# A change to a kernel

A Trainium2 kernel in raw Bass. Each change is traced through the code before it is run; then its result is given, and at the end why.

## The inputs

The reference program's inputs, by name, type and shape:

~~~text
x: float32 [4, 1024, 512]
cond_2048: float32 [4, 1024]
cond_1024: float32 [4, 512]
L0_cond_norm1_g: float32 [512]
L0_cond_norm1_b: float32 [512]
L0_cond_norm2_g: float32 [512]
L0_cond_norm2_b: float32 [512]
L0_cond_Wx: float32 [1024, 512]
L0_cond_bx: float32 [1024]
L0_cond_Wz: float32 [1024, 512]
L0_cond_bz: float32 [1024]
L0_cond_Wf: float32 [512, 1024]
L0_cond_bf: float32 [512]
L0_cond_Wada: float32 [1536, 1024]
L0_cond_bada: float32 [1536]
L0_cond_Wc1: float32 [1024, 1024]
L0_cond_bc1: float32 [1024]
L0_cond_Wc2: float32 [1024, 1024]
L0_cond_bc2: float32 [1024]
L0_cond_Wdbc1: float32 [96, 1024]
L0_cond_Wdt1: float32 [1024, 64]
L0_cond_bdt1: float32 [1024]
L0_cond_Alog1: float32 [1024, 16]
L0_cond_Dp1: float32 [1024]
L0_cond_Wdbc2: float32 [96, 1024]
L0_cond_Wdt2: float32 [1024, 64]
L0_cond_bdt2: float32 [1024]
L0_cond_Alog2: float32 [1024, 16]
L0_cond_Dp2: float32 [1024]
~~~

## The kernel

This version passes the check below. Parts that the changes do not touch are left out, as marked.

~~~python
import math
import concourse.bass as bass
from concourse import mybir
from contextlib import ExitStack
fp32 = mybir.dt.float32
ALU = mybir.AluOpType
ACT = mybir.ActivationFunctionType
B, S, D, E, N, R = 4, 1024, 512, 1024, 16, 64
P = 128
TC = 512
NC = B * S // TC
DT = D // P
ET = E // P
KE = E // P
TB = TC // P
RD = R + 2 * N
LOW = -40.0
EPS = 1e-5
PA, PBZ, PZD, PDP, PBX, NP_ = 0, N, N + 1, N + 2, N + 3, N + 4
NU = 2 * B * ET
def setup_kernel(nc, t, scratch):
    with ExitStack() as ctx:
        def sb(name, shape):
            return ctx.enter_context(nc.sbuf_tensor(name, shape, fp32))
        def sem(name):
            return ctx.enter_context(nc.semaphore(name))
        ident, par = t["ident"], t["par_sb"]
        xn2 = sb("xn2", [P, NC * TB, D])
        wada = xn2[:, 0:24, :].rearrange("p a d -> p (a d)").rearrange("p (k m) -> p k m", k=KE)
        wz = sb("wz", [P, KE, D])
        gs = sb("gs", [P, B, 2, D])
# ... lines 32 to 34 left out
        xin = sb("xin", [P, 2, TB, D])
        xsk = sb("xsk", [P, TB, D])
        wdbc = sb("wdbc", [P, 2, KE, RD])
        wproj = sb("wproj", [P, 2, DT, RD])
        dbo = sb("dbo", [RD, 2, TC])
        bfb = sb("bfb", [P, D])
# ... lines 41 to 43 left out
        cols = sb("cols", [P, 2, DT])
        bz = sb("bz", [P, KE])
        dbias = sb("dbias", [RD, 2])
# ... lines 47 to 57 stand in the diff
        wz_in = sem("wz_in")
        wct_in = [sem(f"wct_in{j}") for j in range(2)]
        id_ready, gs_out, gs_in = (sem(n) for n in ("id_ready", "gs_out", "gs_in"))
        cc_step, silu_ready, ada_mm, row_step, par_ready = (sem(n) for n in (
            "cc_step", "silu_ready", "ada_mm", "row_step", "par_ready"))
        fold_mm, wcz_ready, bcz_ready, wczt_mm, wczt_ready = (sem(n) for n in (
            "fold_mm", "wcz_ready", "bcz_ready", "wczt_mm", "wczt_ready"))
        bias_mm = sem("bias_mm")
        wcz_out = [sem(f"wcz_out{j}") for j in range(2)]
        x_in = [sem(f"x_in{j}") for j in range(2)]
# ... lines 68 to 84 stand in the diff
            def load_small():
                for n, src, m in ((0, "g1", 0), (1, "b1", 0), (2, "bada", 0), (3, "bada", 1), (6, "bada", 2)):
                    sp.dma_start(rows[:, n, :], t[src][m * D:(m + 1) * D].partition_broadcast(B)).then_inc(rows_in, 16)
# ... lines 88 to 93 left out
            def gain_round_trip():
                sp.wait_ge(row_step, 5)
                sp.dma_start(scratch["gs"], rows[:, 4:6, :]).then_inc(gs_out, 16)
                sp.dma_start(scratch["gate"], rows[:, 6, :]).then_inc(gs_out, 16)
                sp.wait_ge(gs_out, 32)
                sp.dma_start(gs[:].rearrange("p b m d -> p (b m d)"),
                             scratch["gs"].rearrange("b m d -> (b m d)").partition_broadcast(P)).then_inc(gs_in, 16)
            def store_tokens(c):
# ... lines 102 to 108 stand in the diff
            def store_projection(d, c):
                sp.wait_ge(dbo_ready[d], c + 1)
# ... lines 111 to 116 stand in the diff
                sp.dma_start(wct[:, f % 2], t["wcT"][f]).then_inc(wct_in[f % 2], 16)
                if f == 1:
                    load_small()
                if f in (1, 2):
                    half = slice((f - 1) * KE // 2, f * KE // 2)
                    sp.dma_start(wada[:, half, :], t["wadaT"][:, half, :]).then_inc(wada_in, 16)
                if f == FA + 1:
# ... lines 124 to 175 stand in the diff
            act.dma_start(wz[:], t["Wz"]).then_inc(wz_in, 16)
            nc.scalar.preload_act_table_set("natural_log_exp_and_others")
            act.wait_ge(cc_step, 1)
            nc.scalar.activation(cc[:], cc[:], ACT.Exp, scale=-1.0).then_inc(cc_step, 1)
# ... lines 180 to 184 left out
            nc.scalar.activation(par[:, :, :, PA:PA + N].rearrange("p a e n -> p (a e) n"),
                                 par[:, :, :, PA:PA + N].rearrange("p a e n -> p (a e) n"),
                                 ACT.Exp).then_inc(par_ready, 1)
            act.wait_ge(cols_in, 48)
            def transposed_tokens(c):
                for d in range(DT):
# ... lines 191 to 198 stand in the diff
                    if f >= 2:
                        act.wait_ge(wczt_mm, f - 1)
                    nc.scalar.activation(wcz[:, f % 2, :], ps[f % 2][:], ACT.Copy).then_inc(wcz_ready, 1)
                    act.wait_ge(bias_mm, f + 1)
                    bcz = par[:, f // ET, f % ET, PBZ:PBZ + 1]
                    nc.scalar.activation(bcz, ps[4][:, f:f + 1], ACT.Identity, bias=bcz).then_inc(bcz_ready, 1)
                if f >= 1:
                    act.wait_ge(wczt_mm, f)
                    if f >= 3:
                        act.wait_ge(wcz_out[(f - 1) % 2], 16 * ((f - 1) // 2))
                    nc.scalar.activation(wczt[:, (f - 1) % 2, :], ps[2 + (f - 1) % 2][:], ACT.Copy).then_inc(wczt_ready, 1)
                if f == ET:
                    nc.scalar.activation(wproj[:, 0].rearrange("p a r -> p (a r)"), ps[5][:, 0:DT * RD],
                                         ACT.Copy).then_inc(proj_ready[0], 1)
# ... lines 213 to 219 stand in the diff
                        act.wait_ge(dbo_out[0], 32 * c)
                    nc.scalar.activation(dbo[:, 0, :], ps[5][0:RD, :], ACT.Identity,
                                         bias=dbias[:, 0:1]).then_inc(dbo_ready[0], 1)
        @block.vector
        def _(dve):
# ... lines 225 to 238 left out
            nc.vector.tensor_tensor(rows[:, 4, :], rows[:, 0, :], rows[:, 3, :], ALU.mult)
            nc.vector.tensor_tensor(rows[:, 1, :], rows[:, 1, :], rows[:, 3, :], ALU.mult).then_inc(row_step, 1)
            dve.wait_ge(row_step, 3)
            nc.vector.tensor_tensor(rows[:, 5, :], rows[:, 1, :], rows[:, 2, :], ALU.add).then_inc(row_step, 1)
# ... lines 243 to 249 stand in the diff
                            dve.wait_ge(x_in[k], 16 * (b + 1))
                        if half == 1:
                            dve.wait_ge(x1_ready, TB * c + j + 1)
                        nc.vector.bn_stats(st[:, j, :], xin[:, k, j, :]).then_inc(stats_step, 1)
                    dve.wait_ge(stats_step, 16 * c + 8 * half + TB)
                    nc.vector.memset(pad[:], 0.0)
# ... lines 256 to 282 stand in the diff
            dve.wait_ge(proj_ready[1], 2)
            dve.wait_ge(bcz_ready, NF)
# ... lines 285 to 291 stand in the diff
                nc.vector.tensor_scalar(dbo[:, 1, :], ps[c % 2][0:RD, :], dbias[:, 1:2], None,
                                        ALU.add).then_inc(dbo_ready[1], 1)
        @block.tensor
        def _(pe):
# ... lines 296 to 340 left out
            for f in range(NF + 1):
# ... lines 342 to 347 left out
                for k in range(KE):
                    if f < NF:
                        last = nc.tensor.matmul(ps[f % 2][:], wct[:, f % 2, k, :], wz[:, k, :],
# ... lines 351 to 357 stand in the diff
                if f == FA:
                    pe.wait_ge(row_step, 5)
                if f == 0:
                    pe.wait_ge(fold_in, 48)
                if f < NF:
                    for k in range(KE):
# ... lines 364 to 370 stand in the diff
                    if c >= 1:
                        pe.wait_ge(dbo_ready[0], c)
# ... lines 373 to 381 stand in the diff
               8: (10, 0), 9: (10, 1), 10: (12, 0), 11: (12, 1), 12: (14, 0), 13: (14, 1)}
SEQ = ET * N
HR = 4
DR = 3
BR = 3
KD = R + N + 1
# ... lines 388 to 391 left out
POOLED = [q for q in range(NU * N) if kind(q) != "A"]
# ... lines 393 to 396 left out
def ssm_kernel(nc, t, scratch):
    with ExitStack() as ctx:
        def sb(name, shape):
            return ctx.enter_context(nc.sbuf_tensor(name, shape, fp32))
        def sem(name):
# ... lines 402 to 444 stand in the diff
        def wtile(k):
            return k % (2 * ET)
        def pair(k):
            return k // (2 * ET) * ET + k % ET
        def half(h):
            return slice(h * TC, (h + 1) * TC)
# ... lines 451 to 455 left out
            return k // (2 * ET) * ET + (ET - 1 if backward(k) else k % ET - 1)
        def z_step(k):
# ... lines 458 to 463 stand in the diff
            else:
# ... lines 465 to 491 left out
        def wait_loaded(eng, i):
            if i == TAIL - 1:
                eng.wait_ge(last_in, 48)
            else:
                eng.wait_ge(yp_in, 48 * (i + 1))
        @block.sync
        def _(sp):
            def load_weights(k):
# ... lines 500 to 505 stand in the diff
            def load_tokens(b, h):
                sp.dma_start(xn[:, h], scratch["xn"][2 * b + h]).then_inc(xn_in[h], 16)
            def load_b(i):
                q = POOLED[i]
                g = q // SEQ
                sp.dma_start(bst[:, i % BR, :],
                             scratch["bc"][g % 2, g // 2, q % N, :].partition_broadcast(P)).then_inc(b_in[i % BR], 16)
# ... lines 513 to 515 left out
            def load_gate(b):
                sp.dma_start(gateb[:], scratch["gate"][b].partition_broadcast(P)).then_inc(gate_in, 16)
# ... lines 518 to 527 left out
                sp.dma_start(skip_tile(i), scratch["xs"][i // TB, :, i % TB, :]).then_inc(landed, 16)
# ... lines 529 to 532 left out
            def store_gated(k):
                sp.wait_ge(gated, 2 * pair(k) + 2)
                sp.dma_start(scratch["yg"][k // (2 * ET), k % ET], ybuf[:]).then_inc(yg_out, 16)
# ... lines 536 to 538 left out
            def load_last_gated(e):
# ... lines 540 to 554 stand in the diff
                block_before = projection_of(k - 1) if k > 0 else None
                for c in range(N):
                    q = N * k + c
                    if kind(q) != "A" and before("VP", q) + BR < len(POOLED):
                        i = before("VP", q)
                        sp.wait_ge(pool_b, i + 1)
                        load_b(i + BR)
# ... lines 562 to 569 stand in the diff
                    if c == 0 and backward(k) and e == ET - 1 and k + 1 < NU:
                        for h in range(2):
                            sp.wait_ge(z_mm, 2 * k + h + 1)
                            load_tokens(b + 1, h)
# ... lines 574 to 593 left out
                        sp.dma_start(skip_tile(TAIL + c - ET), scratch["xs"][NC - 2 + (c - ET) // TB, :, c % TB, :]).then_inc(rest_in, 16)
# ... lines 595 to 639 left out
        def _(pe):
            def delta_product(k):
                pe.wait_ge(unit_in[k % 2], 32 * (k // 2 + 1))
                pe.wait_ge(dl_in, 48 * (k // ET + 1))
# ... lines 644 to 649 stand in the diff
                        pe.wait_ge(dut_ready, 2 * k - 1 + h)
                    nc.tensor.matmul(mb[h][:], wdt[:, k % 2, :], dl[:, half(h)], start=True, stop=True).then_inc(dps_mm, 1)
            def z_part(k, h, ks):
                if 0 in ks:
# ... lines 654 to 663 stand in the diff
            def mx_part(k, h, ks):
                if 0 in ks:
                    pe.wait_ge(wx_in, 16 * (mx_index(k) + 1))
                    pe.wait_ge(dut_ready, 2 * (k + 1) + h + 1)
                for i in ks:
                    last = nc.tensor.matmul(mb[h][:], wx[:, i * P:(i + 1) * P], xn[:, h, i, :],
                                            start=(i == 0), stop=(i == DT - 1))
                if DT - 1 in ks:
                    last.then_inc(mx_mm, 1)
            def skip_terms(k):
# ... lines 674 to 679 stand in the diff
                last.then_inc(ud_mm, 1)
# ... lines 681 to 687 left out
            def turn_inflow(q):
# ... lines 689 to 691 left out
                for j in range(ET):
                    last = nc.tensor.matmul(slot[q % 2][:, j * P:(j + 1) * P], abuf[:, a % 2, j * P:(j + 1) * P],
# ... lines 694 to 708 stand in the diff
                                            du[:, k % 2, (TB * h + j) * P:(TB * h + j + 1) * P], ident[:],
                                            start=True, stop=True, is_transpose=True)
                last.then_inc(dut_mm, 1)
            def transpose_y(k):
                pe.wait_ge(y_read, k + 1)
                pe.wait_ge(yf_in, 16 * (pair(k) + 1))
                for h in range(2):
# ... lines 716 to 724 left out
                    for j in range(TB):
                        nc.tensor.matmul(bank[:, j * P:(j + 1) * P], yrd[:, (TB * h + j) * P:(TB * h + j + 1) * P],
                                         ident[:], start=(j == 0), stop=False, is_transpose=True, skip_group_check=True)
                    for j in range(TB):
                        last = nc.tensor.matmul(bank[:, j * P:(j + 1) * P], ybuf[:, (TB * h + j) * P:(TB * h + j + 1) * P],
# ... lines 730 to 735 stand in the diff
                    pe.wait_ge(wf_in, 16)
                for e in es:
                    last = nc.tensor.matmul(bank[:], yp_tile(i)[:, e, :], wf[:, e, :], start=(e == 0), stop=(e == ET - 1))
                if ET - 1 in es:
                    last.then_inc(proj_mm, 1)
            def project_last(i, es):
# ... lines 742 to 757 left out
                for e in es:
                    last = nc.tensor.matmul(tail_bank(i), gated_tile(e)[:, j * P:(j + 1) * P], wf[:, e, :],
                                            start=(e == 0), stop=(e == ET - 1))
                if ET - 1 in es:
# ... lines 762 to 770 stand in the diff
                e, zs = k % ET, z_step(k)
                new_b = (k + 1) % ET == 0
                for c in range(N):
# ... lines 774 to 780 left out
                    if q >= 3:
# ... lines 782 to 787 stand in the diff
                        transpose_y(k - 1)
                    if k + 1 < NU:
                        if zs <= c < zs + 4:
                            z_part(k + 1, (c - zs) // 2, range((c - zs) % 2 * 2, (c - zs) % 2 * 2 + 2))
                        if c == zs + 4 and new_b:
                            turn_b((k + 1) // ET)
                        if c == (zs + 5 if new_b else zs + 4):
                            turn_du(k + 1, 0)
                        if c == zs + 6:
# ... lines 797 to 802 stand in the diff
                    if k == NU - 1 and c == 1:
                        pe.wait_ge(dut_ready, 2 * NU)
                    if k == NU - 1 and 1 <= c <= 4:
                        project(projection_of(k), mb[1], range(2 * (c - 1), 2 * c))
# ... lines 807 to 822 left out
        def _(act):
# ... lines 824 to 834 left out
            def softplus_end(k):
                act.wait_ge(soft_step, 3 * k + 3)
                nc.scalar.activation(soft[:], soft[:], ACT.Ln, bias=1.0).then_inc(soft_ready, 1)
            def skip_half(k, h):
                f = wtile(k)
# ... lines 840 to 846 stand in the diff
                act.wait_ge(mx_mm, i + 1)
                nc.scalar.activation(soft[:, half(h)], mb[h][:], ACT.Relu,
                                     bias=par[:, 0, k % ET, PBX:PBX + 1]).then_inc(sig_step, 1)
# ... lines 850 to 863 left out
            def scale_half(q, h):
# ... lines 865 to 869 left out
                for j in range(TB * h, TB * h + TB):
                    last = nc.scalar.activation(abuf[:, a % 2, j * P:(j + 1) * P], dut[:, j * P:(j + 1) * P],
                                                ACT.Copy, scale=bt[:, g % 2, j, n:n + 1])
# ... lines 873 to 890 stand in the diff
                f, zs = wtile(k), z_step(k)
                new_b = (k + 1) % ET == 0
                for c in range(N):
# ... lines 894 to 899 left out
                        decays = dec[:]
# ... lines 901 to 906 stand in the diff
                    if c in SCALE_STEPS:
# ... lines 908 to 913 stand in the diff
                        if c == 4:
# ... lines 915 to 926 left out
                        sigmoid_half(k, 0)
# ... lines 928 to 934 stand in the diff
                pool.wait_ge(b_in[i % BR], 16 * (i // BR + 1))
                pool.wait_ge(du_ready, 2 * k + 2)
                if i >= DR:
                    pool.wait_ge(scanned, POOLED[i - DR] + 1)
# ... lines 939 to 973 left out
        def _(dve):
# ... lines 975 to 981 left out
            def inflow_half(k, h):
                f = wtile(k)
                dve.wait_ge(ud_ready, 2 * k + h + 1)
                dve.wait_ge(delta_ready, 2 * k + h + 1)
# ... lines 986 to 992 stand in the diff
                dve.wait_ge(sig_ready, 2 * mx_index(k) + h + 1)
# ... lines 994 to 1061 left out
def build(nc, t):
    with ExitStack() as ctx:
        scratch = {
            "gs": nc.dram_tensor("gs_s", (B, 2, D), fp32).ap(),
            "gate": nc.dram_tensor("gate_s", (B, D), fp32).ap(),
            "wz": nc.dram_tensor("wz_s", (2 * ET, P, D), fp32).ap(),
            "xn": nc.dram_tensor("xn_s", (NC, P, DT, TC), fp32).ap(),
            "dl": nc.dram_tensor("dl_s", (2, NC, R, TC), fp32).ap(),
            "bc": nc.dram_tensor("bc_s", (2, B, 2 * N, S), fp32).ap(),
            "xs": nc.dram_tensor("xs_s", (NC, P, TB, D), fp32).ap(),
# ... lines 1072 to 1080 stand in the diff
    import numpy as np
    import concourse.bacc as bacc
# ... lines 1083 to 1087 left out
    xc = x.reshape(NC, TB, P, D).transpose(0, 2, 1, 3)
    par = np.concatenate([np.concatenate([
        tiles(a[f"Alog{d}"]),
        *(tiles(a[n].reshape(E, 1)) for n in (f"bc{d}", f"bc{d}", f"Dp{d}", "bx"))], axis=2)[:, None]
        for d in (1, 2)], axis=1)
# ... lines 1093 to 1119 left out
~~~

## The check

Each version is built for the chip and then run in the instruction-level simulator with its race detector on. The run must end, and the outputs must be finite and agree with the reference within bounds. A version can fail by a data race, a semaphore race, a deadlock, NaN or inf, wrong values, a read of memory that it has not written, or a refusal by the build. The simulator fills memory that was never written with NaN and refuses most reads of bytes that still belong to an earlier tile. The race detector takes semaphore waits and drains, with what follows from them, as order. Queue order serves between TensorE's matmuls and transposes, except in the row-tile case below; on another engine it does not order a compute instruction's write after an earlier compute instruction's read, whatever the distance. It also counts as data races, when nothing orders them, two engines on one PSUM bank and 32-partition quadrant, reads included; two matmuls from different row tiles of one tiling mode into one bank and quadrant; and two Pool instructions in which different Q7 cores both read or both write the same 16 partitions, the cores being counted from each operand's start partition. A wait on an engine's compute instruction covers its earlier compute instructions. Most reads of SBUF or PSUM bytes last written under another tensor's name are refused, padding included.

## Change 1, to the kernel above

~~~diff
--- before.py
+++ after.py
@@ -47,11 +47,10 @@
         st = sb("st", [P, TB, 6])
         mv = sb("mv", [P, TB, 2])
         ve = sb("ve", [P, TB])
-        rs = sb("rs", [P, TB])
+        rs = sb("rs", [P, 2, TB])
+        off = sb("off", [P, TB])
         mhalf = sb("mhalf", [P, TB])
         pad = sb("pad", [P, 1])
-        gain = sb("gain", [P, D])
-        shift = sb("shift", [P, D])
         ps = [ctx.enter_context(nc.psum_tensor(f"ps{i}", [P, TC], fp32)) for i in range(8)]
         c_in, wada_in, rows_in, fold_in, cols_in = (sem(n) for n in
                                                     ("c_in", "wada_in", "rows_in", "fold_in", "cols_in"))
@@ -68,17 +67,22 @@
         stats_step, ve_ready, rs_ready, gain_ready, n1_ready, x1_ready, xsk_ready, n2_ready, xsk_out = (
             sem(n) for n in ("stats_step", "ve_ready", "rs_ready", "gain_ready", "n1_ready", "x1_ready",
                              "xsk_ready", "n2_ready", "xsk_out"))
+        off_ready, wproj_out = sem("off_ready"), sem("wproj_out")
+        unit_in, xn_in, dl_in, b_in, ones_ready = (t[n] for n in ("unit_in", "xn_in", "dl_in", "b_in", "ones_ready"))
+        wz0, wdt, dl, bst, xn0 = (t[n] for n in ("wzs", "wdt", "dl", "bst", "xn0"))
         xnt_mm, xnt_ready = sem("xnt_mm"), sem("xnt_ready")
         dbc_mm, dbo_ready, proj_ready = ([sem(f"{n}{d}") for d in range(2)] for n in (
             "dbc_mm", "dbo_ready", "proj_ready"))
         xnt_out = sem("xnt_out")
+        xnt_first = [sem(f"xnt_first{c}") for c in range(2)]
         dbo_out = [sem(f"dbo_out{j}") for j in range(2)]
         block = ctx.enter_context(nc.Block())
         def xn_tile(c, d):
             return xn2[:, TB * c:TB * (c + 1), d * P:(d + 1) * P]
         NF = 2 * ET
-        FA = 3
-        FX = NF + 1 - NC
+        FA = 2
+        FX = 8
+        FN = FX - 1
         @block.sync
         def _(sp):
             sp.dma_start(ct[:], t["cT"]).then_inc(c_in, 16)
@@ -102,7 +106,7 @@
                 sp.wait_ge(xnt_ready, DT * (c + 1))
                 for d in range(DT):
                     sp.dma_start(scratch["xn"][c, :, d, :].rearrange("p (j t) -> p j t", j=TB),
-                                 xn_tile(c, d)).then_inc(xnt_out, 16)
+                                 xn_tile(c, d)).then_inc(xnt_first[c] if c < 2 else xnt_out, 16)
             def store_folded(g):
                 sp.wait_ge(wczt_ready, g + 1)
                 sp.dma_start(scratch["wz"][g], wczt[:, g % 2, :]).then_inc(wcz_out[g % 2], 16)
@@ -111,6 +115,19 @@
                 sp.dma_start(scratch["dl"][d, c], dbo[0:R, d, :]).then_inc(dbo_out[d], 16)
                 sp.dma_start(scratch["bc"][d, c // 2, :, c % 2 * TC:(c % 2 + 1) * TC],
                              dbo[R:RD, d, :]).then_inc(dbo_out[d], 16)
+            def load_first_units():
+                for k in range(2):
+                    sp.wait_ge(wcz_out[k], 16)
+                    sp.dma_start(wz0[:, k, :], scratch["wz"][k]).then_inc(unit_in[k], 16)
+                    sp.dma_start(wdt[:, k, :], t["wdtT"][k]).then_inc(unit_in[k], 16)
+            def load_first_products():
+                sp.wait_ge(dbo_out[0], 64)
+                sp.wait_ge(ones_ready, 1)
+                for h in range(2):
+                    sp.dma_start(dl[0:R, h * TC:(h + 1) * TC], scratch["dl"][0, h]).then_inc(dl_in, 16)
+                sp.dma_start(dl[R:R + N, :], scratch["bc"][0, 0, 0:N, :]).then_inc(dl_in, 16)
+                for i in range(BR):
+                    sp.dma_start(bst[:, i, :], scratch["bc"][0, 0, POOLED[i], :].partition_broadcast(P)).then_inc(b_in[i], 16)
             for f in range(NF):
                 if f >= 2:
                     sp.wait_ge(bias_mm, f - 1)
@@ -124,52 +141,67 @@
                     gain_round_trip()
                 if f >= FX + 1:
                     store_tokens(f - FX - 1)
-                    store_projection(0, f - FX - 1)
+                    if f - FX - 1 < 2:
+                        store_projection(0, f - FX - 1)
                 if f >= 3:
                     store_folded(f - 3)
+                if f == 4:
+                    load_first_units()
+                if f == FX + 4:
+                    load_first_products()
+                    for h in range(2):
+                        sp.wait_ge(xnt_first[h], 16 * DT)
+                        sp.dma_start(xn0[:, h], scratch["xn"][h]).then_inc(xn_in[h], 16)
             store_folded(NF - 3)
             for c in range(NF - FX - 1, NC):
                 store_tokens(c)
-                store_projection(0, c)
             for g in range(NF - 2, NF):
                 store_folded(g)
-            for c in range(NC):
+            sp.wait_ge(proj_ready[1], 2)
+            sp.wait_ge(proj_ready[0], 2)
+            sp.dma_start(scratch["wproj"], wproj[:].rearrange("p a k r -> p (a k r)")).then_inc(wproj_out, 16)
+            sp.dma_start(scratch["dbias"], dbias[:]).then_inc(wproj_out, 16)
+            for c in range(2):
                 store_projection(1, c)
             for j in range(2):
                 sp.wait_ge(wcz_out[j], 16 * NF // 2)
-                sp.wait_ge(dbo_out[j], 32 * NC)
-            sp.wait_ge(xnt_out, 16 * DT * NC)
+            sp.wait_ge(dbo_out[1], 64)
+            sp.wait_ge(wproj_out, 32)
+            sp.wait_ge(xnt_out, 16 * DT * (NC - 2))
         @block.gpsimd
         def _(pool):
-            nc.gpsimd.memset(mhalf[:], -0.5)
             nc.gpsimd.memset(ident[:], 0.0).then_inc(id_ready, 1)
             pool.wait_ge(id_ready, 1)
             nc.gpsimd.affine_select(out=ident[:], in_=ident[:], compare_op=ALU.not_equal, fill=1.0, base=0,
                                     pattern=[[-1, P]], channel_multiplier=1).then_inc(id_ready, 1)
+            pool.wait_ge(id_ready, 2)
+            nc.gpsimd.memset(dl[R:KD, :], 1.0).then_inc(ones_ready, 1)
+            pool.wait_ge(ones_ready, 1)
+            nc.gpsimd.memset(mhalf[:], -0.5).then_inc(id_ready, 1)
+            pool.wait_ge(id_ready, 3)
             pool.wait_ge(wada_in, 32)
             for k in range(2):
                 pool.dma_start(xin[:, k], t["x"][k]).then_inc(x_in[k], 16)
             pool.wait_ge(gs_in, 16)
             pool.wait_ge(cols_in, 48)
-            with pool.Fori(0, NC // 2) as b:
-                for k in range(2):
-                    c = 2 * b + k
-                    for half in range(2):
-                        pool.wait_ge(ve_ready, 2 * c + half + 1)
-                        nc.gpsimd.tensor_tensor(rs[:], ve[:], mhalf[:], ALU.pow).then_inc(rs_ready, 1)
-                    pool.wait_ge(x1_ready, TB * c + TB)
-                    if k == 1:
-                        pool.wait_ge(xsk_out, 16 * c)
-                    for j in range(TB):
-                        last = nc.gpsimd.tensor_tensor(xsk[:, j, :], xin[:, k, j, :], bfb[:], ALU.add)
-                    last.then_inc(xsk_ready, 1)
-                    pool.wait_ge(xsk_ready, c + 1)
-                    pool.dma_start(scratch["xs"][c], xsk[:]).then_inc(xsk_out, 16)
+            for c in range(NC):
+                k = c % 2
+                for half in range(2):
+                    pool.wait_ge(ve_ready, 2 * c + half + 1)
+                    if half == 1 and c > 0:
+                        pool.wait_ge(n2_ready, TB * c)
+                    nc.gpsimd.tensor_tensor(rs[:, half, :], ve[:], mhalf[:], ALU.pow).then_inc(rs_ready, 1)
+                pool.wait_ge(x1_ready, TB * c + TB)
+                if c > 0:
+                    pool.wait_ge(xsk_out, 16 * c)
+                for j in range(TB):
+                    last = nc.gpsimd.tensor_tensor(xsk[:, j, :], xin[:, k, j, :], bfb[:], ALU.add)
+                last.then_inc(xsk_ready, 1)
+                pool.wait_ge(xsk_ready, c + 1)
+                pool.dma_start(scratch["xs"][c], xsk[:]).then_inc(xsk_out, 16)
+                if c + 2 < NC:
                     pool.wait_ge(n2_ready, TB * (c + 1))
                     pool.dma_start(xin[:, k], t["x"][c + 2]).then_inc(x_in[k], 16)
-                pool.wait_ge(xsk_out, 16 * c + 16)
-            for k in range(2):
-                pool.wait_ge(x_in[k], 16 * (NC // 2 + 1))
             pool.wait_ge(xsk_out, 16 * NC)
         @block.scalar
         def _(act):
@@ -191,8 +223,17 @@
                     act.wait_ge(xnt_mm, DT * c + d + 1)
                     nc.scalar.activation(xn_tile(c, d), ps[7][:].rearrange("p (j t) -> p j t", j=TB), ACT.Identity,
                                          scale=cols[:, 0, d:d + 1], bias=cols[:, 1, d:d + 1]).then_inc(xnt_ready, 1)
+            def normalised(c):
+                act.wait_ge(off_ready, c + 1)
+                if c == 0:
+                    act.wait_ge(ada_mm, 3)
+                for j in range(TB):
+                    nc.scalar.activation(xn2[:, TB * c + j, :], xin[:, c % 2, j, :], ACT.Identity, scale=rs[:, 1, j:j + 1],
+                                         bias=off[:, j:j + 1]).then_inc(n2_ready, 1)
             for f in range(NF + 1):
-                if f >= FX:
+                if FN <= f < FN + NC:
+                    normalised(f - FN)
+                if FX <= f < FX + NC:
                     transposed_tokens(f - FX)
                 if f < NF:
                     act.wait_ge(fold_mm, f + 1)
@@ -213,7 +254,7 @@
                     nc.scalar.activation(dbias[:, 0:1], ps[5][0:RD, DT * RD:DT * RD + 1],
                                          ACT.Copy).then_inc(proj_ready[0], 1)
                     act.wait_ge(proj_ready[0], 2)
-                if f >= FX:
+                if FX <= f < FX + 2:
                     c = f - FX
                     act.wait_ge(dbc_mm[0], c + 1)
                     if c >= 1:
@@ -243,7 +284,8 @@
             dve.wait_ge(ada_mm, 3)
             nc.vector.tensor_tensor(rows[:, 6, :], ps[7][0:B, :], rows[:, 6, :], ALU.add).then_inc(row_step, 1)
             dve.wait_ge(gs_in, 16)
-            def normalise(c, b, k):
+            def normalise(c):
+                b, k = c // 2, c % 2
                 for half in range(2):
                     for j in range(TB):
                         if half == 0 and j == 0:
@@ -256,27 +298,26 @@
                     for j in range(TB):
                         nc.vector.bn_aggr(mv[:, j, :], st[:, j, :]).then_inc(stats_step, 1)
                     dve.wait_ge(stats_step, 16 * c + 8 * half + 8)
+                    if c > 0 or half > 0:
+                        dve.wait_ge(rs_ready, 2 * c + half)
                     nc.vector.tensor_scalar(ve[:], mv[:, :, 1], EPS, None, ALU.add).then_inc(ve_ready, 1)
                     if half == 0:
                         for j in range(TB):
                             nc.vector.scalar_tensor_tensor(out=xin[:, k, j, :], in0=xin[:, k, j, :], scalar=mv[:, j, 0:1],
-                                                           in1=gain[:], op0=ALU.subtract, op1=ALU.mult).then_inc(n1_ready, 1)
+                                                           in1=gs[:, b, 0, :], op0=ALU.subtract, op1=ALU.mult).then_inc(n1_ready, 1)
                         dve.wait_ge(rs_ready, 2 * c + 1)
                         for j in range(TB):
                             dve.wait_ge(n1_ready, TB * c + j + 1)
-                            nc.vector.scalar_tensor_tensor(out=xin[:, k, j, :], in0=xin[:, k, j, :], scalar=rs[:, j:j + 1],
-                                                           in1=shift[:], op0=ALU.mult, op1=ALU.add).then_inc(x1_ready, 1)
+                            nc.vector.scalar_tensor_tensor(out=xin[:, k, j, :], in0=xin[:, k, j, :], scalar=rs[:, 0, j:j + 1],
+                                                           in1=gs[:, b, 1, :], op0=ALU.mult, op1=ALU.add).then_inc(x1_ready, 1)
                     else:
                         dve.wait_ge(rs_ready, 2 * c + 2)
-                        for j in range(TB):
-                            nc.vector.tensor_scalar(xn2[:, bass.ds(TB * c + j, 1), :], xin[:, k, j, :], mv[:, j, 0:1],
-                                                    rs[:, j:j + 1], ALU.subtract, ALU.mult).then_inc(n2_ready, 1)
-            with dve.Fori(0, NC // 2) as b:
-                nc.vector.tensor_copy(gain[:], gs[:, bass.ds(b, 1), 0, :])
-                nc.vector.tensor_copy(shift[:], gs[:, bass.ds(b, 1), 1, :]).then_inc(gain_ready, 1)
-                dve.wait_ge(gain_ready, b + 1)
-                for k in range(2):
-                    normalise(2 * b + k, b, k)
+                        if c > 0:
+                            dve.wait_ge(n2_ready, TB * c)
+                        nc.vector.scalar_tensor_tensor(out=off[:], in0=mv[:, :, 0], scalar=-1.0, in1=rs[:, 1, :],
+                                                       op0=ALU.mult, op1=ALU.mult).then_inc(off_ready, 1)
+            for c in range(NC):
+                normalise(c)
             dve.wait_ge(wczt_mm, NF)
             nc.vector.tensor_copy(wproj[:, 1].rearrange("p a r -> p (a r)"), ps[6][:, 0:DT * RD]).then_inc(proj_ready[1], 1)
             nc.vector.tensor_copy(dbias[:, 1:2], ps[6][0:RD, DT * RD:DT * RD + 1]).then_inc(proj_ready[1], 1)
@@ -285,7 +326,7 @@
             nc.vector.tensor_scalar(par[:, 0, :, PBX], par[:, 0, :, PBX], -LOW, None, ALU.add).then_inc(par_ready, 1)
             nc.vector.tensor_tensor(par[:, :, :, PZD], par[:, :, :, PBZ], par[:, :, :, PDP],
                                     ALU.mult).then_inc(par_ready, 1)
-            for c in range(NC):
+            for c in range(2):
                 dve.wait_ge(dbc_mm[1], c + 1)
                 if c >= 1:
                     dve.wait_ge(dbo_out[1], 32 * c)
@@ -351,7 +392,7 @@
                                                 start=(k == 0), stop=(k == KE - 1))
                         if k == KE - 1:
                             last.then_inc(fold_mm, 1)
-                    if f >= FX and k % 2 == 1:
+                    if FX <= f < FX + NC and k % 2 == 1:
                         transpose_tokens(f - FX, k // 2)
                 if f >= 1:
                     transposed(f - 1)
@@ -364,7 +405,7 @@
                         last = nc.tensor.matmul(ps[4][:, f:f + 1], wct[:, f % 2, k, :], bz[:, k:k + 1],
                                                 start=(k == 0), stop=(k == KE - 1), skip_group_check=True)
                     last.then_inc(bias_mm, 1)
-                if f >= FX:
+                if FX <= f < FX + 2:
                     c = f - FX
                     pe.wait_ge(proj_ready[0], 2)
                     pe.wait_ge(xnt_ready, DT * (c + 1))
@@ -373,9 +414,7 @@
                     project(0, c, ps[5])
             pe.wait_ge(wcz_ready, NF)
             pe.wait_ge(proj_ready[1], 2)
-            for c in range(NC):
-                if c >= 2:
-                    pe.wait_ge(dbo_ready[1], c - 1)
+            for c in range(2):
                 project(1, c, ps[c % 2])
 KINDS = "VPVVAVAPAVAPAPAV"
 SCALE_STEPS = {0: (4, 0), 2: (4, 1), 3: (6, 0), 5: (6, 1), 6: (8, 0), 7: (8, 1),
@@ -402,43 +441,45 @@
             return ctx.enter_context(nc.semaphore(name))
         ident, par = t["ident"], t["par_sb"]
         cres = sb("cres", [P, N, S])
-        bst = sb("bst", [P, BR, S])
+        bst, dl, xn, wz, wdt = (t[n] for n in ("bst", "dl", "xn0", "wzs", "wdt"))
         dbu = sb("dbu", [P, DR, S])
         hbuf = sb("hbuf", [P, HR, S])
-        xn = sb("xn", [P, 2, DT, TC])
-        dl = sb("dl", [KD, S])
         delta, du = (sb(n, [P, 2, S]) for n in ("delta", "du"))
         soft, ud, yrd, silu, ybuf, dec, dut = (sb(n, [P, S]) for n in (
             "soft", "ud", "yrd", "silu", "ybuf", "dec", "dut"))
         abuf = sb("abuf", [P, 2, S])
         bt = sb("bt", [P, 2, ET, N])
         wf = sb("wf", [P, ET, D])
-        wz = sb("wzs", [P, 2, D])
-        wdt = sb("wdt", [KD, 2, P])
         wx = sb("wx", [P, D])
         skip, xres, gateb = (sb(n, [P, D]) for n in ("skip", "xres", "gateb"))
         y = ctx.enter_context(nc.psum_tensor("y", [P, S], fp32))
         slot = [ctx.enter_context(nc.psum_tensor(f"slot{i}", [P, S], fp32)) for i in range(2)]
         mb = [ctx.enter_context(nc.psum_tensor(f"mb{i}", [P, TC], fp32)) for i in range(2)]
-        b_in = [sem(f"b_in{i}") for i in range(BR)]
+        b_in, unit_in, xn_in, dl_in, ones_ready = (t[n] for n in ("b_in", "unit_in", "xn_in", "dl_in", "ones_ready"))
         c_in = [sem(f"c_in{n}") for n in range(N)]
-        unit_in, xn_in = ([sem(f"{n}{j}") for j in range(2)] for n in ("unit_in", "xn_in"))
         last_in = sem("last_in")
         rest_in, early_in, tile6_in, rest_step, rest_ready, tail_step, tail_ready = (sem(n) for n in (
             "rest_in", "early_in", "tile6_in", "rest_step", "rest_ready", "tail_step", "tail_ready"))
-        dl_in, wx_in, wf_in, yf_in, yp_in, gate_in, si_in = (sem(n) for n in (
-            "dl_in", "wx_in", "wf_in", "yf_in", "yp_in", "gate_in", "si_in"))
+        wx_in, wf_in, yf_in, yp_in, gate_in, si_in = (sem(n) for n in (
+            "wx_in", "wf_in", "yf_in", "yp_in", "gate_in", "si_in"))
         y_out, yg_out, out_out, si_out = (sem(n) for n in ("y_out", "yg_out", "out_out", "si_out"))
         turned, bt_mm, dut_mm, scaled, bt_ready, dut_ready = (sem(n) for n in (
             "turned", "bt_mm", "dut_mm", "scaled", "bt_ready", "dut_ready"))
-        ones_ready, dps_mm, z_mm, mx_mm, ytr_mm, ud_mm, summed, proj_mm = (sem(n) for n in (
-            "ones_ready", "dps_mm", "z_mm", "mx_mm", "ytr_mm", "ud_mm", "summed", "proj_mm"))
+        dps_mm, z_mm, mx_mm, ytr_mm, ud_mm, summed, proj_mm = (sem(n) for n in (
+            "dps_mm", "z_mm", "mx_mm", "ytr_mm", "ud_mm", "summed", "proj_mm"))
         soft_step, soft_ready, ud_ready, decay_ready, y_read, sig_step, sig_ready = (sem(n) for n in (
             "soft_step", "soft_ready", "ud_ready", "decay_ready", "y_read", "sig_step", "sig_ready"))
         delta_ready, du_ready, scanned, dve_prod, silu_ready, gated, proj_read = (sem(n) for n in (
             "delta_ready", "du_ready", "scanned", "dve_prod", "silu_ready", "gated", "proj_read"))
         pool_b, pool_prod, res_step, out_ready = (sem(n) for n in ("pool_b", "pool_prod", "res_step", "out_ready"))
+        xc_in, pj_in, dbc_mm, dbc_ready, dbc_out = (sem(n) for n in (
+            "xc_in", "pj_in", "dbc_mm", "dbc_ready", "dbc_out"))
         block = ctx.enter_context(nc.Block())
+        xc = wf[:, 0:DT, :]
+        wproj = wf[:, DT:DT + 2, :].rearrange("p a d -> p (a d)")[:, 0:2 * DT * RD].rearrange(
+            "p (a k r) -> p a k r", a=2, k=DT)
+        dbias = wf[0:RD, DT:DT + 2, :].rearrange("p a d -> p (a d)")[:, 2 * DT * RD:2 * DT * RD + 2]
+        dbc = wf[0:RD, DT + 2:DT + 4, :]
         TAIL = (B - 1) * ET
         def backward(k):
             return k // ET % 2 == 1
@@ -458,6 +499,10 @@
             return 9 if gates(k) else 7
         def projection_of(k):
             return (k // (2 * ET) - 1) * ET + k % ET if gates(k) and k >= 2 * ET else None
+        def dbc_job(k):
+            return k - ET - 1 if ET < k < ET + 1 + NC - 2 else None
+        def z_bank(k, h):
+            return mb[h][:] if k > 0 else y[:, half(h)]
         def wait_scanned_out(eng, q):
             if kind(q) == "V":
                 eng.wait_ge(dve_prod, before("V", q + 1))
@@ -500,6 +545,8 @@
                 sp.dma_start(wz[:, k % 2, :], scratch["wz"][wtile(k)]).then_inc(unit_in[k % 2], 16)
                 sp.dma_start(wdt[:, k % 2, :], t["wdtT"][wtile(k)]).then_inc(unit_in[k % 2], 16)
             def load_dl(g):
+                if g >= 2:
+                    sp.wait_ge(dbc_out, 128 * (g // 2))
                 for h in range(2):
                     sp.dma_start(dl[0:R, half(h)], scratch["dl"][g % 2, g // 2 * 2 + h]).then_inc(dl_in, 16)
                 sp.dma_start(dl[R:R + N, :], scratch["bc"][g % 2, g // 2, 0:N, :]).then_inc(dl_in, 16)
@@ -540,15 +587,15 @@
                 k = NU - ET + e
                 sp.wait_ge(yg_out, 16 * (pair(k) + 1))
                 sp.dma_start(gated_tile(e), scratch["yg"][B - 1, e]).then_inc(early_in if e < ET - 2 else tile6_in, 16)
-            load_weights(0)
-            sp.wait_ge(ones_ready, 1)
-            load_dl(0)
-            for h in range(2):
-                load_tokens(0, h)
+            def store_dbc(j):
+                c = j + 2
+                for d in range(2):
+                    sp.wait_ge(dbc_ready, 2 * j + d + 1)
+                    sp.dma_start(scratch["dl"][d, c], dbc[0:R, d, :]).then_inc(dbc_out, 16)
+                    sp.dma_start(scratch["bc"][d, c // 2, :, c % 2 * TC:(c % 2 + 1) * TC],
+                                 dbc[R:RD, d, :]).then_inc(dbc_out, 16)
             for i in range(BR):
-                load_b(i)
                 load_c(0, i)
-            load_weights(1)
             for k in range(NU):
                 b, e = k // (2 * ET), k % ET
                 block_now = projection_of(k)
@@ -562,8 +609,18 @@
                     if k == 0 and c + BR < N:
                         load_c(0, c + BR)
                     if k == ET and c == 0:
+                        load_gate(0)
+                        sp.dma_start(wproj.rearrange("p a k r -> p (a k r)"), scratch["wproj"]).then_inc(pj_in, 16)
+                        sp.dma_start(dbias, scratch["dbias"]).then_inc(pj_in, 16)
+                    if k == 2 * ET and c == 0:
+                        sp.wait_ge(dbc_out, 64 * (NC - 2))
                         sp.dma_start(wf[:], t["wfT"].rearrange("e p d -> p e d")).then_inc(wf_in, 16)
-                        load_gate(0)
+                    if c == 5 and k > 0 and dbc_job(k - 1) is not None:
+                        store_dbc(dbc_job(k - 1))
+                    if c == 7 and dbc_job(k) is not None:
+                        if dbc_job(k) > 0:
+                            sp.wait_ge(dbc_mm, 2 * dbc_job(k))
+                        sp.dma_start(xc, scratch["xn"][dbc_job(k) + 2]).then_inc(xc_in, 16)
                     if c == 0 and k + 2 < NU:
                         sp.wait_ge(z_mm, 2 * k + 2)
                         load_weights(k + 2)
@@ -644,6 +701,8 @@
                 for h in range(2):
                     if k >= 2 and has_mx(k - 2):
                         pe.wait_ge(silu_ready, 2 * mx_index(k - 2) + h + 1)
+                    elif k >= 2 and dbc_job(k - 2) is not None:
+                        pe.wait_ge(dbc_ready, 2 * dbc_job(k - 2) + h + 1)
                     elif k >= 2 and h == 0 and projection_of(k - 2) is not None:
                         pe.wait_ge(proj_read, projection_of(k - 2) + 1)
                     elif k >= 1:
@@ -654,10 +713,10 @@
                     pe.wait_ge(xn_in[h], 16 * (k // (2 * ET) + 1))
                     if k > 0 and gates(k - 1):
                         pe.wait_ge(gated, 2 * pair(k - 2) + h + 1)
-                    else:
+                    elif k > 0:
                         pe.wait_ge(delta_ready, 2 * k + h + 1)
                 for i in ks:
-                    last = nc.tensor.matmul(mb[h][:], wz[:, k % 2, i * P:(i + 1) * P], xn[:, h, i, :],
+                    last = nc.tensor.matmul(z_bank(k, h), wz[:, k % 2, i * P:(i + 1) * P], xn[:, h, i, :],
                                             start=(i == 0), stop=(i == DT - 1))
                 if DT - 1 in ks:
                     last.then_inc(z_mm, 1)
@@ -674,6 +733,8 @@
                 pe.wait_ge(ud_ready, 2 * k + 2)
                 if k > 0:
                     pe.wait_ge(y_read, k)
+                else:
+                    pe.wait_ge(du_ready, 2)
                 for j in range(ET):
                     last = nc.tensor.matmul(y[:, j * P:(j + 1) * P], ud[:, j * P:(j + 1) * P], ident[:],
                                             start=(j % TB == 0), stop=False, is_transpose=True, skip_group_check=True)
@@ -694,15 +755,17 @@
                                             ident[:], start=True, stop=True, is_transpose=True)
                 last.then_inc(turned, 1)
             def turn_b(g):
-                pe.wait_ge(du_ready, 2 * ET * g + 1)
+                bank = mb[0] if g > 0 else slot[1]
+                if g > 0:
+                    pe.wait_ge(du_ready, 2 * ET * g + 1)
                 pe.wait_ge(dl_in, 48 * (g + 1))
                 for j in range(ET):
-                    last = nc.tensor.matmul(mb[0][:, j * N:(j + 1) * N], dl[R:R + N, j * P:(j + 1) * P],
+                    last = nc.tensor.matmul(bank[:, j * N:(j + 1) * N], dl[R:R + N, j * P:(j + 1) * P],
                                             ident[R:R + N, R:R + N], start=True, stop=True, is_transpose=True)
                 last.then_inc(bt_mm, 1)
             def turn_du(k, h):
                 pe.wait_ge(du_ready, 2 * k + h + 1)
-                if h == 0 and k % ET == 0:
+                if h == 0 and k % ET == 0 and k > 0:
                     pe.wait_ge(bt_ready, k // ET + 1)
                 for j in range(TB):
                     last = nc.tensor.matmul(mb[h][:, j * P:(j + 1) * P],
@@ -730,6 +793,14 @@
                                                 ident[:], start=False, stop=(j == TB - 1), is_transpose=True,
                                                 skip_group_check=True)
                     last.then_inc(ytr_mm, 1)
+            def make_dbc(j, d):
+                if d == 0:
+                    pe.wait_ge(xc_in, 16 * (j + 1))
+                    pe.wait_ge(pj_in, 32)
+                for i in range(DT):
+                    last = nc.tensor.matmul(mb[d][0:RD, :], wproj[:, d, i, :], xc[:, i, :],
+                                            start=(i == 0), stop=(i == DT - 1))
+                last.then_inc(dbc_mm, 1)
             def project(i, bank, es):
                 if 0 in es:
                     wait_loaded(pe, i)
@@ -762,9 +833,9 @@
                     last.then_inc(proj_mm, 1)
             pe.wait_ge(ones_ready, 1)
             delta_product(0)
+            turn_b(0)
             for h in range(2):
                 z_part(0, h, range(DT))
-            turn_b(0)
             for h in range(2):
                 turn_du(0, h)
             for k in range(NU):
@@ -782,6 +853,9 @@
                         sum_chunk(q - 3)
                     if c == 0 and k > 0 and has_mx(k - 1):
                         mx_part(k - 1, 1, range(2, DT))
+                    if c == 0 and k > 0 and dbc_job(k - 1) is not None:
+                        pe.wait_ge(dut_ready, 2 * k + 2)
+                        make_dbc(dbc_job(k - 1), 1)
                     if c == 0 and k > 0 and projection_of(k - 1) is not None:
                         project(projection_of(k - 1), mb[0], range(ET // 2, ET))
                     if c == 7 and gates(k):
@@ -797,6 +871,9 @@
                             turn_du(k + 1, 1)
                     if has_mx(k) and c >= 13:
                         mx_part(k, (c - 13) // 2, range((c - 13) % 2 * 2, (c - 13) % 2 * 2 + 2))
+                    if c == 15 and dbc_job(k) is not None:
+                        pe.wait_ge(dut_ready, 2 * (k + 1) + 1)
+                        make_dbc(dbc_job(k), 0)
                     if c == 15 and projection_of(k) is not None and k + 1 < NU:
                         pe.wait_ge(dut_ready, 2 * (k + 1) + 1)
                         project(projection_of(k), mb[0], range(0, ET // 2))
@@ -840,7 +917,7 @@
                 act.wait_ge(z_mm, 2 * k + h + 1)
                 if k > 0:
                     act.wait_ge(ud_mm, k)
-                nc.scalar.activation(ud[:, half(h)], mb[h][:], ACT.Identity, scale=par[:, f // ET, f % ET, PDP:PDP + 1],
+                nc.scalar.activation(ud[:, half(h)], z_bank(k, h), ACT.Identity, scale=par[:, f // ET, f % ET, PDP:PDP + 1],
                                      bias=par[:, f // ET, f % ET, PZD:PZD + 1]).then_inc(ud_ready, 1)
             def sigmoid_half(k, h):
                 i = 2 * mx_index(k) + h
@@ -873,18 +950,25 @@
                 last.then_inc(scaled, 1)
             def copy_bt(g):
                 act.wait_ge(bt_mm, g + 1)
-                nc.scalar.activation(bt[:, g % 2].rearrange("p e n -> p (e n)"), mb[0][:, 0:ET * N],
+                bank = mb[0] if g > 0 else slot[1]
+                nc.scalar.activation(bt[:, g % 2].rearrange("p e n -> p (e n)"), bank[:, 0:ET * N],
                                      ACT.Copy).then_inc(bt_ready, 1)
             def copy_dut(k, h):
                 act.wait_ge(dut_mm, 2 * k + h + 1)
                 if k > 0:
                     act.wait_ge(scaled, len(SCALE_STEPS) * k - 1 + h)
                 nc.scalar.activation(dut[:, half(h)], mb[h][:], ACT.Copy).then_inc(dut_ready, 1)
+            def evict_dbc(j, d):
+                act.wait_ge(dbc_mm, 2 * j + d + 1)
+                if j > 0:
+                    act.wait_ge(dbc_out, 64 * j)
+                nc.scalar.activation(dbc[:, d, :], mb[d][0:RD, :], ACT.Identity,
+                                     bias=dbias[:, d:d + 1]).then_inc(dbc_ready, 1)
             softplus_start(0)
             softplus_end(0)
+            copy_bt(0)
             for h in range(2):
                 skip_half(0, h)
-            copy_bt(0)
             for h in range(2):
                 copy_dut(0, h)
             for k in range(NU):
@@ -901,6 +985,8 @@
                     else:
                         if q >= 2:
                             wait_scanned_out(act, q - 2)
+                        elif q == 1:
+                            act.wait_ge(bt_ready, 1)
                         decays = slot[q % 2][:]
                     nc.scalar.activation(decays, delta[:, k % 2, :], ACT.Exp,
                                          scale=par[:, f // ET, f % ET, PA + c:PA + c + 1]).then_inc(decay_ready, 1)
@@ -908,6 +994,8 @@
                         scale_half(N * k + SCALE_STEPS[c][0], SCALE_STEPS[c][1])
                     if c == 1 and k > 0 and has_mx(k - 1):
                         sigmoid_half(k - 1, 1)
+                    if c in (0, 1) and k > 0 and dbc_job(k - 1) is not None:
+                        evict_dbc(dbc_job(k - 1), c)
                     if c == 2 and k > 0:
                         copy_y(k - 1)
                     if k + 1 < NU:
@@ -928,7 +1016,6 @@
             copy_y(NU - 1)
         @block.gpsimd
         def _(pool):
-            nc.gpsimd.memset(dl[R:KD, :], 1.0).then_inc(ones_ready, 1)
             def inflow(i):
                 q = POOLED[i]
                 k = q // N
@@ -986,7 +1073,7 @@
                 if k >= 2:
                     dve.wait_ge(pool_b, before("VP", N * (k - 1)))
                     dve.wait_ge(dut_mm, 2 * (k - 1))
-                nc.vector.scalar_tensor_tensor(out=du[:, k % 2, half(h)], in0=mb[h][:],
+                nc.vector.scalar_tensor_tensor(out=du[:, k % 2, half(h)], in0=z_bank(k, h),
                                                scalar=par[:, f // ET, f % ET, PBZ:PBZ + 1],
                                                in1=delta[:, k % 2, half(h)], op0=ALU.add, op1=ALU.mult).then_inc(du_ready, 1)
             def silu_half(k, h):
@@ -1072,9 +1159,18 @@
             "yf": nc.dram_tensor("yf_s", (B * ET, P, S), fp32).ap(),
             "si": nc.dram_tensor("si_s", (B * ET, P, S), fp32).ap(),
             "yg": nc.dram_tensor("yg_s", (B, ET, P, S), fp32).ap(),
+            "wproj": nc.dram_tensor("wproj_s", (P, 2 * DT * RD), fp32).ap(),
+            "dbias": nc.dram_tensor("dbias_s", (RD, 2), fp32).ap(),
         }
         t["ident"] = ctx.enter_context(nc.sbuf_tensor("ident", [P, P], fp32))
         t["par_sb"] = ctx.enter_context(nc.sbuf_tensor("par", [P, 2, ET, NP_], fp32))
+        for name, shape in (("xn0", [P, 2, DT, TC]), ("bst", [P, BR, S]), ("dl", [KD, S]),
+                            ("wzs", [P, 2, D]), ("wdt", [KD, 2, P])):
+            t[name] = ctx.enter_context(nc.sbuf_tensor(name, shape, fp32))
+        for name in ("dl_in", "ones_ready"):
+            t[name] = ctx.enter_context(nc.semaphore(name))
+        for name, count in (("b_in", BR), ("unit_in", 2), ("xn_in", 2)):
+            t[name] = [ctx.enter_context(nc.semaphore(f"{name}{i}")) for i in range(count)]
         setup_kernel(nc, t, scratch)
         ssm_kernel(nc, t, scratch)
 def kernel(**inputs):
~~~

### Trace

1. Hunks in order.
 - Setup tensors: `rs` becomes `[P, 2, TB]`, `off` is new, `gain` and `shift` go. `xnt_first` is added; FA=2, FX=8, FN=7.
 - SP: stores only projections 0 and 1, preloads `wz0`, `wdt`, `dl`, `bst`, `xn0`, and stores `wproj` and `dbias`.
 - Pool: takes over the `dl` ones memset and unrolls its loop.
 - ACT: `normalised(c)` writes `xn2`. DVE computes `off`.
 - SSM: five buffers move to `t`, `wf` is aliased as `xc`, `wproj`, `dbias` and `dbc`, and projections 2..7 run in units 9..14.
 - Unit 0 puts z in `y` and the B transposes in `slot[1]`.

2. Space. The outer buffers are ident 512, par 1280, xn0 16384, bst 12288, dl 4096, wzs 4096, wdt 1024, so 39680 bytes. SSM: cres 65536, dbu 12288, hbuf 16384, delta and du 16384, seven of 4096 = 28672, abuf 8192, bt 1024, wf 16384, wx 2048, three of 2048 = 6144; that is 173056. The total is 212736 against about 208 KiB. The five moved tensors counted in this phase before, so its total has not changed.
 Setup: the printed tensors, with wct 8192, wcz and wczt 4096 each and rows 14336 inferred from their use, give 168960, and 39680 more makes 208640. The small tensors add about 0.6 KB. Lines 32-34 and 41-43 are left out, so this sum rests partly on inference, but about 3.7 KB remains.

3. Normalisation, c=0. DVE half 0 writes `ve`, Pool writes `rs[:,0]`, and DVE applies it after `rs_ready` 1. Half 1 waits `rs_ready` 1 before rewriting `ve`, and Pool writes `rs[:,1]`. DVE waits 2 and writes `off` = -mean*rs. ACT's Identity with scale rs and bias off gives (x-mean)*rs.
 For c=1, Pool waits `n2_ready` 4 before `rs[:,1]`, and DVE waits 4 before `off`. Can the next `bn_aggr` overwrite `mv` while `off` still reads it? `stats_step >= 16*c+TB` waits for a later DVE `bn_stats`, which covers `off`. Pool's rs[1] write also follows DVE's read through `ve_ready`.

4. `xin` reuse: Pool loads c+2 after `n2_ready` TB*(c+1). ACT's reads are then done, and DVE's follow through `off_ready`. Pool's own `xsk` reads precede its `xsk_ready` wait. The last trips, c=6 and 7, load nothing. The `wada` bytes in `xn2` are overwritten only after `ada_mm` 3.

5. Setup loop. ACT at f=7 normalises 0; at f=8 it normalises 1 and evicts transposes of 0. PE at f=8 transposes chunk 0, runs `transposed(7)`, issues bias 8, then waits `proj_ready[0]` 2. ACT reaches those increments in the same trip: it needs `bias_mm` 9, `wczt_mm` 8 and `wcz_out[1]` 48. Is store 5 issued in time? SP does `store_folded(5)` at f=8, needing only `bias_mm` 7. SP at f=9 then waits for ACT's f=8 dbo, and no cycle forms. FX=8=ET therefore holds. At f=15 chunk 7 is transposed; SP stores it after the loop.
 FA=2: SP loads the second wada half at f=2 after `bias_mm` 1, and the gain trip at f=3 follows. The ada matmul lines are left out, so their banks cannot be checked.

6. Preloads. `load_first_units` waits `wcz_out[k]` 16. `load_first_products` at f=12 waits `dbo_out[0]` 64, which is all four stores from f=9 and f=10, and `ones_ready`. The memset of partitions 64..80 starts at another partition than the neighbouring Pool writes; `pool.wait_ge(id_ready, 2)` and `pool.wait_ge(ones_ready, 1)` fence it on both sides. `xn0` follows `xnt_first` 64. Increments are `dl_in` 48, `unit_in` 32 each, `b_in` 16 each and `xn_in` 16 each, matching the SSM waits.
 At the end SP waits `dbo_out[1]` 64, `wproj_out` 32, `xnt_out` 16*4*6, and it already waited `xnt_first`. No DMA reading a freed setup buffer is left over.

7. Unit 0. PE writes delta to `mb`, B transposes to `slot[1]`, z to the two banks of `y`. ACT runs softplus, `copy_bt(0)`, then `skip_half` in matching order. ACT and DVE both read `y` bank h; DVE's `ud_ready` 2k+h+1 orders them. Could `skip_terms(0)` overwrite z early? It waits `ud_ready` 2 and the new `du_ready` 2. `slot[1]` is next written by the q=1 decay after `bt_ready` 1; the first A chunk is q=4, on `slot[0]`. `turn_du(0,h)` waits `du_ready`, which follows `delta_ready` and so the `mb` reads.

8. Late projections, first job k=9, j=0. SP loads `wproj` and `dbias` at k=8 and `xc` at k=9, c=7. PE at c=15 waits `dut_ready` 21 (unit 10, half 0, copied out of `mb[0]`) and writes `mb[0][0:96]`. At k=10, c=0 it waits 22 and writes `mb[1]`. ACT evicts both at c=0 and 1, and `delta_product(11)` waits `dbc_ready` 1 and 2 before reusing the banks. Since `make_dbc` already waited for the dut copies, replacing the `dut_ready` branch loses nothing. Projections into `mb` start only at k>=16, disjoint from 9..14.

9. `dbc` reuse: ACT waits `dbc_out` 64*j, and SP stores at c=5 after `dbc_ready`. Reload of `xc` waits `dbc_mm` 2*j. Does SP at c=5 block something ACT needs at c=1? The printed loads run three chunks ahead, so no cycle shows. Job 5 runs at k=14 and is stored at k=15, c=5.

10. DRAM order: `load_dl(2)` waits 128, jobs 0 and 1; `load_dl(6)` waits 384. `load_b` and `load_c` for batch 1 have no wait of their own. However, `store_dbc(4)` at k=14 waits for an ACT instruction that already waited `dbc_out` 256, so batches 1 and 2 have landed by unit 15. Full `wf` loads at k=16 after 384, which follows every PE and ACT read of the aliases. Counts of different jobs cannot mix, since job j+1's stores follow the full 64*(j+1).

11. Operands: `wproj` alias 768 floats plus 2 for `dbias` fit in 1024. Matmul output is 96 by 512, one bank, and the bias is `[96,1]`. All are written before being read, under the name `wf`.

12. No fault followed from the printed lines. The riskiest new access is the reuse of `mb` by `make_dbc`, closed by the `dut_ready` waits and by `dbc_ready` in `delta_product`. Next comes z in `y`, closed by `pe.wait_ge(du_ready, 2)`. The remaining doubt lies in left-out lines: the ada banks and the small setup tensors. The forecast is a pass.

Verdict before the run: it passes the check (chance of passing: 80 in 100).

### Result

The version passed the check. It also gave the right result on a Trainium2 chip.

## Why change 1 passed

A near version failed with a data race:

~~~text
RaceCondition: Serialization hazard (Pool instruction with Q7 core 4 writing SBUF partitions 64-79 then Pool instruction with Q7 core 0 writing SBUF partitions 64-79): the earlier instruction is Pool instruction #5 and engine Pool is only synchronized with Pool instructions through #4 when the current instruction issues; two Q7 cores both reading, or both writing, the same 16 SBUF partitions at the same time can corrupt data and hang the Pool engine (seen on trn2 hardware). Make the Pool engine wait for the earlier instruction's completion before it issues the current one.
Earlier instruction:
I-214 :  PL Memset out=[dt.float32@mhalf_set:[[4, 128], [1, 4]]] mode=Const constant=3204448256 
[cut]
~~~

From that version to this one:

~~~diff
--- before.py
+++ after.py
@@ -75,4 +75,5 @@
             "dbc_mm", "dbo_ready", "proj_ready"))
         xnt_out = sem("xnt_out")
+        xnt_first = [sem(f"xnt_first{c}") for c in range(2)]
         dbo_out = [sem(f"dbo_out{j}") for j in range(2)]
         block = ctx.enter_context(nc.Block())
@@ -106,5 +107,5 @@
                 for d in range(DT):
                     sp.dma_start(scratch["xn"][c, :, d, :].rearrange("p (j t) -> p j t", j=TB),
-                                 xn_tile(c, d)).then_inc(xnt_out, 16)
+                                 xn_tile(c, d)).then_inc(xnt_first[c] if c < 2 else xnt_out, 16)
             def store_folded(g):
                 sp.wait_ge(wczt_ready, g + 1)
@@ -150,5 +151,5 @@
                     load_first_products()
                     for h in range(2):
-                        sp.wait_ge(xnt_out, 16 * DT * (h + 1))
+                        sp.wait_ge(xnt_first[h], 16 * DT)
                         sp.dma_start(xn0[:, h], scratch["xn"][h]).then_inc(xn_in[h], 16)
             store_folded(NF - 3)
@@ -167,13 +168,16 @@
             sp.wait_ge(dbo_out[1], 64)
             sp.wait_ge(wproj_out, 32)
-            sp.wait_ge(xnt_out, 16 * DT * NC)
+            sp.wait_ge(xnt_out, 16 * DT * (NC - 2))
         @block.gpsimd
         def _(pool):
-            nc.gpsimd.memset(mhalf[:], -0.5)
-            nc.gpsimd.memset(dl[R:KD, :], 1.0).then_inc(ones_ready, 1)
             nc.gpsimd.memset(ident[:], 0.0).then_inc(id_ready, 1)
             pool.wait_ge(id_ready, 1)
             nc.gpsimd.affine_select(out=ident[:], in_=ident[:], compare_op=ALU.not_equal, fill=1.0, base=0,
                                     pattern=[[-1, P]], channel_multiplier=1).then_inc(id_ready, 1)
+            pool.wait_ge(id_ready, 2)
+            nc.gpsimd.memset(dl[R:KD, :], 1.0).then_inc(ones_ready, 1)
+            pool.wait_ge(ones_ready, 1)
+            nc.gpsimd.memset(mhalf[:], -0.5).then_inc(id_ready, 1)
+            pool.wait_ge(id_ready, 3)
             pool.wait_ge(wada_in, 32)
             for k in range(2):
~~~

The new ones memset is the tightest place. `nc.gpsimd.memset(dl[R:KD, :], 1.0)` covers partitions 64 to 80. Pool counts Q7 cores from the operand's start partition, so core 0 writes 64-79. A full-height memset starts at 0, so core 4 writes 64-79. Two cores writing the same 16 partitions need a completion wait between the instructions. The rule comes from the check and the message, which gives the hazard as real on trn2.

The near version issued the `mhalf` memset, the `dl` memset and the `ident` memset with no wait among them. Its message names the `mhalf` memset as the earlier instruction, with core 4 against core 0 on 64-79. The later one is cut off, but core 0 on 64-79 needs a start at partition 64, and of the three memsets only that of `dl` has it. The `dl` to `ident` pair there had the same overlap with cores 0 and 4; no report of it is shown. The diff also gives chunks 0 and 1 their own `xnt_first` semaphores; the message does not concern that.

Here `pool.wait_ge(id_ready, 2)` makes the ident work complete before the `dl` memset, and `pool.wait_ge(ones_ready, 1)` makes the `dl` memset complete before `mhalf` is written. The increment and `pool.wait_ge(id_ready, 3)` then order `mhalf` before later Pool work.

The trace in hindsight. The forecast was right, and step 6 decided it: it named both fences around the `dl` memset, without spelling out that core 0 and core 4 share partitions 64-79. The last step ranked `mb` reuse higher.

Step 5 is false in "needing only `bias_mm` 7": `store_folded(5)` also waits `wczt_ready` 6, which ACT gives in trip 6, so no cycle follows.

Steps 2 and 5 rested partly on left-out lines: the inferred sizes of `wct`, `wcz`, `wczt` and `rows`, and the ada banks. Step 8 did not mention `has_mx`, whose definition is also left out. The pass settles that setup fits and that the ada and `mb` uses raise no race in the simulator. The correct chip result is this version's own run.

To carry over. When a Pool memset of a partition slice moves beside full-height Pool instructions, count Q7 cores from each operand's start partition and look for a completion wait on both sides wherever different cores meet on the same 16 partitions.
